# A change to a kernel

A Trainium2 kernel in raw Bass. Each change is traced through the code before it is run; then its result is given, and at the end why.

## The inputs

The reference program's inputs, by name, type and shape:

~~~text
x: float32 [128, 128, 64]
adj: float32 [128, 128, 128]
nodemask: float32 [128, 128]
L0_gnn_W1: float32 [128, 192]
L0_gnn_b1: float32 [192]
L0_gnn_W2: float32 [192, 64]
L0_gnn_b2: float32 [64]
L1_gnn_W0: float32 [64, 128]
L1_gnn_b0: float32 [128]
L1_gnn_W1: float32 [128, 128]
L1_gnn_b1: float32 [128]
L1_gnn_W2: float32 [128, 128]
L1_gnn_b2: float32 [128]
L1_gnn_Wout: float32 [128, 64]
L1_gnn_bout: float32 [64]
L2_gnn_weight: float32 [64, 64]
L2_gnn_bias: float32 [64]
L2_gnn_gamma: float32 [64]
L2_gnn_beta: float32 [64]
L3_gnn_t: float32 []
L3_gnn_W1: float32 [128, 64]
L3_gnn_b1: float32 [64]
L3_gnn_W2: float32 [64, 64]
L3_gnn_b2: float32 [64]
L3_gnn_E1: float32 [128, 64]
L3_gnn_be1: float32 [64]
L3_gnn_E2: float32 [64, 1]
L3_gnn_be2: float32 [1]
~~~

## The kernel

This version passes the check below. Parts that the changes do not touch are left out, as marked.

~~~python
import concourse.bass as bass
from concourse import mybir
from contextlib import ExitStack
F32 = mybir.dt.float32
F16 = mybir.dt.float16
I32 = mybir.dt.int32
ALU = mybir.AluOpType
ACT = mybir.ActivationFunctionType
AX = mybir.AxisListType
def gnn_stack_kernel(nc, a, out):
    B, N, F = a["x"].shape
    H = a["L0_gnn_W2"].shape[0]
    D1 = a["L1_gnn_W0"].shape[1]
    GS = 4
    NG = B // GS
    NI = NG // 2
    SU = 4
    SC = 2 * SU
    SS = 3
    SB = 2
    SW = 256
    MAXR = -(-N // SC)
    MINC = 2
    NC = MAXR - MINC
    MAXC = MAXR
    DIV, SH = 21846, 16
    EPS = 1e-5
    KEY = 257.0
    XC = 512
# ... lines 30 to 32 left out
    with ctx:
        def sb(name, shape, dt=F32):
            return ctx.enter_context(nc.sbuf_tensor(name, shape, dt))
        def sem(name):
            return ctx.enter_context(nc.semaphore(name))
        x = sb("x_all", [N, B * F])
        adjT = sb("adjT_all", [N, B * N])
        ident = sb("ident", [N, N])
        ident16 = sb("ident16", [N, N], F16)
        rankw = sb("rankw", [N, N], F16)
        ones16 = sb("ones16", [N, N], F16)
        ones = sb("ones", [N, N])
        key_i = sb("key_i", [N, MAXC + 1], I32)
        slot_key = sb("slot_key", [N, MAXC + 1])
        before16 = sb("before16", [N, N], F16)
        row_i = sb("row_i", [N, N], I32)
        row16 = sb("row16", [N, N], F16)
        row_slots = sb("row_slots", [N, N], F16)
        cand_i = sb("cand_i", [N, NC], I32)
        cand = sb("cand", [N, NC])
        eps_col = sb("eps_col", [N, 1])
        w1a = sb("w1a", [F, H])
        w1b = sb("w1b", [F, H])
        wac = sb("wac", [F + 1, 2 * H])
        wmax = sb("wmax", [N, 1])
        wmax_all = sb("wmax_all", [N, 1])
        wexp = sb("wexp", [N, 1])
        wscale = sb("wscale", [N, 1])
        unscale = sb("unscale", [N, 1])
# ... lines 62 to 70 left out
        l2w = sb("l2w", [2 * F, 2 * F])
# ... lines 72 to 74 left out
        l3wa = sb("l3wa", [2 * F, 2 * F])
        l3wb = sb("l3wb", [2 * F, 2 * F])
        l3wd = sb("l3wd", [F, F])
        l3b1 = sb("l3b1", [2 * F, 1])
        l3w2 = sb("l3w2", [2 * F, 2 * F])
        l3b2 = sb("l3b2", [N, F])
        nm_in = sb("nm_in", [B, N])
        nm = sb("nm", [N, B])
        rcnt = sb("rcnt", [N, 1])
        cnt_col = sb("cnt_col", [N, 1])
        bn6 = sb("bn6", [N, B, 6])
        var = sb("var", [N, B])
        dif = sb("dif", [N, B])
        msum = sb("msum", [N, B])
        std = sb("std", [N, B])
        rstd = sb("rstd", [N, B])
        nmr = sb("nmr", [N, B])
# ... lines 92 to 132 left out
        hT0 = sb("hT0", [F + 1, 2, GS * N])
# ... lines 134 to 137 left out
        hm2 = sb("hm2", [N, 2, 2 * N])
        hmTa = sb("hmTa", [N, 2, N])
        hmTb = sb("hmTb", [H - N + 1, 2, GS * N])
        SLOT = (1, 2, 4, 5)
# ... lines 142 to 147 left out
        slots = ctx.enter_context(nc.psum_tensor("slot_banks", [N, 4 * 512], F32))
        bank = [slots[:, n * 512:(n + 1) * 512] for n in range(4)]
        bank += [ctx.enter_context(nc.psum_tensor(f"bank{n}", [N, 512], F32)) for n in range(4, 8)]
        adj_v = a["adj"].rearrange("b i j -> i b j")
        x_v = a["x"].rearrange("b n f -> n b f")
        out_v = out.rearrange("b n f -> n b f")
        x3 = x[:, :].rearrange("p (b f) -> p b f", f=F)
        ds = bass.ds
        s_w0 = sem("layer0_weights_loaded")
        s_w = sem("later_weights_loaded")
        s_x = [sem(f"x_loaded{n}") for n in range(4)]
        s_adj = [sem(f"adj_loaded{p}") for p in range(2)]
        s_const = sem("constants_made")
        s_pstep = sem("pool_setup_step")
        s_vstep = sem("vector_setup_step")
        s_wmax = sem("weight_max_ready")
        s_wall = sem("weight_max_spread")
        s_nmT = sem("nodemask_transposed")
        s_nm = sem("nodemask_copied")
        s_cnt = sem("nodemask_counted")
        s_bn = sem("layernorm_stats_made")
        s_lnstep = sem("layernorm_step")
        s_var64 = sem("variances_ready")
        s_std = sem("std_ready")
        s_rstd = sem("rstd_ready")
        s_ln = sem("layernorm_scales_ready")
# ... lines 174 to 177 left out
        loads0 = [
# ... lines 179 to 184 left out
        loads = [
# ... lines 186 to 197 left out
            (l3w2[0:F, 0:F], a["L3_gnn_W2"]), (l3w2[F:2 * F, F:2 * F], a["L3_gnn_W2"]),
            (l3b2[:, :], spread(a["L3_gnn_b2"], F)),
        ]
        ALL_W0 = 16 * len(loads0)
        ALL_W = 16 * len(loads)
# ... lines 203 to 334 stand in the diff
        s_rank = sem("ranks_made")
        s_rs = sem("ranks_copied")
# ... lines 337 to 348 left out
        s_hostT = sem("host_ranks_copied")
        s_rs2 = sem("host_slot_ranks_made")
        s_h = sem("h_normalised")
        s_hTp = sem("h_transposed")
        s_hT = sem("h_transpose_copied")
# ... lines 354 to 376 left out
        def known(v):
            return isinstance(v, int)
        def pe_adj(pe, g, p, use):
            pe.wait_ge(s_adj[p], use * 16 + 16)
            pe.wait_ge(s_hostT, g)
            for q in range(GS):
                last = nc.tensor.transpose(pA3[:, q * N:(q + 1) * N], adj_in[:, p, q * N:(q + 1) * N], ident[:, :])
            last.then_inc(s_adjTp, 1)
        def pe_h(pe, g):
            for q in range(GS):
                last = nc.tensor.transpose(pH[0:F, q * N:(q + 1) * N], h0[:, q * F:(q + 1) * F], ident[:, :])
# ... lines 388 to 395 stand in the diff
            pe.wait_ge(s_mask, g + 1)
            pe.wait_ge(s_host, g)
            for q in range(GS):
                last = nc.tensor.matmul(pSmall[:, q:q + 1], mask[:, p, q * N:(q + 1) * N], ones16[:, 0:1],
                                        start=True, stop=True)
            last.then_inc(s_dc, 1)
# ... lines 402 to 405 left out
        def pe_first_rows(pe, g):
            pe.wait_ge(s_n, g + 1)
            nc.tensor.matmul(pSmall[:, 0:GS], before16[:, :], pieces[:, :], start=True, stop=True).then_inc(s_st, 1)
# ... lines 409 to 414 left out
        def pe_host_ranks(pe, g, p):
# ... lines 416 to 420 left out
            for q in range(GS):
                cols = slice(q * N, (q + 1) * N)
                nc.tensor.matmul(pA3[:, cols], rankT[:, cols], host[:, p, cols], start=False, stop=(q == GS - 1))
            for q in range(GS):
                cols = slice(q * N, (q + 1) * N)
                last = nc.tensor.matmul(pH[:, cols], host[:, p, cols], ident16[:, :], start=True, stop=True)
            last.then_inc(s_hr, 1)
        def pe_ac(pe, b, g, p, q):
            pe.wait_ge(s_hT, g + 1)
            pe.wait_ge(s_hi, b)
            if not (known(b) and b < 4):
                pe.wait_ge(s_hmT, b - 3)
            nc.tensor.matmul(pAC[:, 0:2 * H], hT0[:, p, q * N:(q + 1) * N], wac[:, :], start=True, stop=True)\
              .then_inc(s_AC, 1)
        def pe_transpose_sum(pe, b, g, p, q):
            pe.wait_ge(s_hm, b + 1)
            pe.wait_ge(s_hostT, g + 1)
# ... lines 438 to 449 left out
            nc.tensor.matmul(pT[:, N:2 * N], hm2[:, q % 2, N:2 * N], part, start=False, stop=True).then_inc(s_T, 1)
# ... lines 451 to 532 left out
        def act_adj(act, g, p):
            act.wait_ge(s_adjTp, g + 1)
            nc.scalar.activation(adjT[:, ds(g * (GS * N), GS * N)], pA3[:, :], ACT.Copy)
            nc.scalar.activation(sgn[:, :], pA3[:, :], ACT.Sign).then_inc(s_sg, 1)
            act.wait_ge(s_sg, g + 1)
            nc.scalar.activation(mask[:, p, :], sgn[:, :], ACT.Relu).then_inc(s_mask, 1)
# ... lines 539 to 541 left out
        def act_h(act, g):
            act.wait_ge(s_hTp, g)
            for q in range(GS):
                last = nc.scalar.activation(h0[:, q * F:(q + 1) * F], x[:, ds((g * GS + q) * F, F)], ACT.Relu,
                                            bias=nmr[:, ds(g * GS + q, 1)], scale=rstd[:, ds(g * GS + q, 1)])
            last.then_inc(s_h, 1)
        def act_rank(act, g, p, first, count):
            act.wait_ge(s_rank, g + 1)
            for t in range(first, first + count):
                last = nc.scalar.activation(rs[:, p, :, t, :], pA3[:, :].rearrange("p (q j) -> p q j", q=GS),
                                            ACT.Copy, bias=-float(t))
            if first + count == SC:
                last.then_inc(s_rs, 1)
        def act_rank_nodes(act, g):
            act.wait_ge(s_rkT, g + 1)
            act.wait_ge(s_first, g + 1)
            for q in range(GS):
                cols = slice(q * N, (q + 1) * N)
                last = nc.scalar.activation(rankT[:, cols], pA3[:, cols], ACT.Identity, bias=shift[:, q:q + 1])
            last.then_inc(s_rankT, 1)
        def act_host_ranks(act, g, p):
            act.wait_ge(s_hr, g + 1)
            nc.scalar.activation(ranks2, pA3[:, :], ACT.Copy)
            nc.scalar.activation(hostT[:, p, :], pH[:, :], ACT.Copy, scale=-1.0).then_inc(s_hostT, 1)
        def act_host_slots(act, g, p):
            act.wait_ge(s_hostT, g + 1)
            for t in range(SS):
                last = nc.scalar.activation(rs2[:, p, :, t, :], ranks2.rearrange("p (q j) -> p q j", q=GS),
                                            ACT.Copy, bias=-float(t))
            last.then_inc(s_rs2, 1)
        def act_degrees(act, g, p, updates):
            act.wait_ge(s_rank, g + 1)
            if updates is not None:
                act.wait_ge(s_W2, updates)
            nc.scalar.activation(hmTb[F:F + 1, p, :], pDeg[F:F + 1, :], ACT.Copy).then_inc(s_deg, 1)
# ... lines 577 to 603 left out
        def act_sum(act, b, p, q):
            act.wait_ge(s_T, b + 1)
            nc.scalar.activation(hmTa[:, q % 2, :], pT[:, 0:N], ACT.Copy, scale=unscale[:, 0:1])
            nc.scalar.activation(hmTb[0:H - N, p, q * N:(q + 1) * N], pT[0:H - N, N:2 * N], ACT.Copy,
                                 scale=unscale[0:H - N, 0:1]).then_inc(s_hmT, 1)
# ... lines 609 to 679 left out
        def dve_difference(dve, pos, old):
            at, at_old = (dve.snap(r, min_val=0, max_val=CH) for r in (pos, old))
            nc.vector.tensor_tensor(onediff[:, ds(at, CH)], onehot[:, ds(at, CH)], onehot[:, ds(at_old, CH)],
                                    ALU.subtract).then_inc(s_D, 1)
        def dve_half(k, q):
            sums = acc[:, q, :].rearrange("p (t h) -> p t h", t=SU)
            nc.vector.scalar_tensor_tensor(out=sums, in0=unit((q + k) % 2, 0, SU), scalar=0.0, in1=sums,
                                           op0=ALU.min, op1=ALU.add).then_inc(s_free[k], 1)
        def dve_slots(dve, b, g, u, q, regs, halfway, middle, beside, summed, late):
# ... lines 689 to 705 left out
            if not (known(b) and b == B - 1):
                g1, p1, q1 = group_of(b, g, u, q, -1)
# ... lines 708 to 724 left out
        def dve_update(dve, b):
# ... lines 726 to 728 left out
            nc.vector.tensor_tensor(xb, pU, xb, ALU.add).then_inc(s_x0, 1)
# ... lines 730 to 736 left out
        def pool_sum(pool, b, g, q, total, first):
# ... lines 738 to 747 left out
            nc.gpsimd.tensor_tensor(acc[:, q, 0:2 * H], acc[:, q, 0:2 * H], acc[:, q, 2 * H:4 * H], ALU.add)
            shared = acc2[:, q % 2, :]
            nc.gpsimd.tensor_tensor(shared[:, 0:H], shared[:, 0:H], shared[:, H:2 * H], ALU.add).then_inc(s_half, 1)
            pool.wait_ge(s_half, b + 1)
            nc.gpsimd.tensor_tensor(hm2[:, q % 2, 0:H], shared[:, 0:H], shared[:, 2 * H:3 * H], ALU.add).then_inc(s_hm, 1)
# ... lines 753 to 758 stand in the diff
                        load_adj(sp, 2 * i + p, p)
            @block.tensor
            def _(pe):
                regs = [pe.alloc_register(f"pe_{r}")
                        for r in ("own_chunk", "own_chunk_before", "onehot_place", "difference")]
# ... lines 764 to 780 stand in the diff
                            pe_ac(pe, b + 2, *group_of(b, g, u, q, -2))
                    def halfway():
                        if nxt is not None:
                            if q == 0:
                                pe_adj(pe, nxt, p, use)
                            if q == 1:
                                pe.wait_ge(s_h, nxt + 1)
# ... lines 788 to 796 left out
                    def between():
                        if not (known(b) and b < 1):
                            pe_transpose_sum(pe, b - 1, *group_of(b, g, u, q, 1))
                        if nxt is not None:
                            if q == 0:
                                if not (known(b) and b < 2):
                                    pe.wait_ge(s_x0, b - 1)
                                pe_degrees(pe, nxt, p)
# ... lines 805 to 809 left out
                pe_transpose_sum(pe, B - 1, NG - 1, 1, 3)
                pe_update(pe, B - 2, NG - 1, 1, 2)
# ... lines 812 to 829 stand in the diff
                        act_seed(act, b, q)
                    if q == 0 and not (known(g) and g == 0):
                        act_host_slots(act, g, u)
                    if not (known(b) and b + 2 >= B):
                        act_ac(act, b + 2, (q + 2) % GS)
                    if nxt is not None and q == 0:
                        act_adj(act, nxt, p)
                    if not (known(b) and b + 1 >= B):
                        act_pads(act, b + 1, *group_of(b, g, u, q, -1))
                    if nxt is not None:
                        if q == 1:
                            act_hT(act, nxt, p)
                            act_rank(act, nxt, p, 0, SC // 2)
                        if q == 2:
                            act_rank(act, nxt, p, SC // 2, SC // 2)
# ... lines 845 to 850 stand in the diff
                        act_sum(act, b - 1, *group_of(b, g, u, q, 1)[1:])
                    if nxt is not None and q == 3:
                        act_host_ranks(act, nxt, p)
                all_iterations(act, step)
                act_shared(act, B - 1, 3)
# ... lines 856 to 877 stand in the diff
                    def halfway():
                        if not (known(b) and b < 2):
# ... lines 880 to 899 left out
                    def late():
                        if nxt is not None:
                            if q == 0:
                                dve_rows(dve, nxt)
                            if q == 1:
# ... lines 905 to 910 stand in the diff
                    dve_update(dve, b)
                    dve_updated_stats(dve, b)
                dve.wait_ge(s_x0, B)
# ... lines 914 to 919 stand in the diff
                pool_low(pool, 0, 0)
                pool_low(pool, 1, 1)
                def step(b, g, u, q, nxt, p, use):
                    if not (known(b) and b + 2 >= B):
                        pool_low(pool, b + 2, (q + 2) % GS)
                    pool_sum(pool, b, g, q, total, first)
                all_iterations(pool, step)
# ... lines 927 to 936 left out
        def norm_h1(u, b, q):
            ins = nc.scalar.activation(h1[:, u, q, 0:F], x[:, ds((b + q) * F, F)], ACT.Relu,
                                       bias=nmr[:, ds(b + q, 1)], scale=rstd[:, ds(b + q, 1)])
            if q == GS - 1:
                ins.then_inc(s_hn1[u], 1)
        def l1_bank(u, st):
            return bank[4 * u + (2 if st == ST - 1 else st % 2)]
        def norm_graph(s_done, u, b, q, last):
            ins = nc.scalar.activation(hn[:, u, SLOT[q] * F:(SLOT[q] + 1) * F], x[:, ds((b + q) * F, F)], ACT.Relu,
                                       bias=nmr[:, ds(b + q, 1)], scale=rstd[:, ds(b + q, 1)])
            if last:
                ins.then_inc(s_done, 1)
        def grp(u, i):
            return 2 * i + u
        with nc.Block() as block:
            @block.tensor
            def _(pe):
# ... lines 954 to 956 left out
                pe.wait_ge(s_w, ALL_W)
                pe.wait_ge(s_one, 1)
                with pe.Fori(0, NI) as i:
                    for st in range(ST):
                        for u in range(2):
# ... lines 962 to 969 left out
                            for q in range(GS if st != 1 else 0):
                                cols = slice(q * N, (q + 1) * N)
# ... lines 972 to 977 left out
                                elif st in (2, 4):
                                    w = l1w1 if st == 2 else l1w2
                                    last = nc.tensor.matmul(ps[:, cols], hid[:, u, cols], w[:, :], start=True, stop=True)
                                else:
                                    last = nc.tensor.matmul(ps[:, q * F:(q + 1) * F], hid[:, u, cols], l1wo[:, :],
                                                            start=True, stop=True)
# ... lines 984 to 991 stand in the diff
                def group_pair(i, more):
                    for st in range(ST):
                        for u in range(2):
                            ps = l1_bank(u, st)
                            if st in (0, 1, 3, 5):
                                act.wait_ge(s_p1[u], ST * i + st + 1)
                            if st == 0:
                                nc.scalar.activation(aggT[:, u, :], ps[0:F + 1, :], ACT.Copy).then_inc(s_c1[u], 1)
                            elif st in (1, 3, 5):
                                nc.scalar.activation(hid[:, u, :], ps[:, :], ACT.Relu).then_inc(s_c1[u], 1)
                            elif more:
                                for q in {2: (0,), 4: (1,), 6: (2, 3)}[st]:
                                    norm_h1(u, GS * grp(u, i + 1), q)
                with act.Fori(0, NI - 1) as i:
                    group_pair(i, True)
                group_pair(NI - 1, False)
            @block.gpsimd
            def _(pool):
                g = nc.gpsimd
                g.memset(h1[:, :, :, F:F + 1], 1.0).then_inc(s_one, 1)
                g.memset(hn[:, :, :], 0.0)
                with pool.Fori(0, NI) as i:
                    for u in range(2):
                        pool.wait_ge(s_p1[u], ST * i + ST - 1)
                        adj_g = adjT[:, ds(grp(u, i) * GS * N, GS * N)].rearrange("p (q j) -> p q j", q=GS)
                        g.tensor_tensor(adj_g, adj_g, ident[:, :].unsqueeze(1).broadcast_to([N, GS, N]), ALU.add)
# ... lines 1018 to 1024 stand in the diff
                def pair_stats(i, first, count):
                    for e in range(first, first + count):
                        last = stats(2 * GS * i + e)
                    return last
                def group_pair(i, before):
                    for st in (2, 4):
                        for u in range(2):
                            dve.wait_ge(s_p1[u], ST * i + st + 1)
                            bias = l1b1 if st == 2 else l1b2
                            nc.vector.tensor_tensor(
                                msg[:, u, :].rearrange("p (q d) -> p q d", q=GS),
                                l1_bank(u, st)[:, :].rearrange("p (q d) -> p q d", q=GS),
                                bias[:, :].unsqueeze(1).broadcast_to([N, GS, D1]), ALU.add).then_inc(s_c1[u], 1)
# ... lines 1038 to 1050 left out
                    for u in range(2):
                        dve.wait_ge(s_c1[u], ST * i + ST)
                        nc.vector.tensor_tensor(up3[u], up3[u],
                                                nm[:, ds(GS * grp(u, i), GS)].unsqueeze(2).broadcast_to([N, GS, F]),
                                                ALU.mult).then_inc(s_t1[u], 1)
                    for u in range(2):
                        xg = x[:, ds(GS * grp(u, i) * F, GS * F)]
                        dve.wait_ge(s_t1[u], 2 * i + 1)
                        nc.vector.tensor_tensor(xg, xg, upd[:, u, :], ALU.add).then_inc(s_t1[u], 1)
# ... lines 1060 to 1084 left out
        with nc.Block() as block:
            @block.tensor
            def _(pe):
# ... lines 1088 to 1109 left out
                            neighbours(*ahead)
                        product(i, u)
                neighbours(0, 0)
# ... lines 1113 to 1120 stand in the diff
                with act.Fori(0, NI - 1) as i:
                    for u in range(2):
                        act.wait_ge(s_agg2[u], i + 1)
                        for q in range(GS):
                            norm_graph(s_hn2[u], u, GS * grp(u, i + 1), q, q == GS - 1)
            @block.vector
# ... lines 1127 to 1133 stand in the diff
                def write_y(i, u):
                    b0 = GS * grp(u, i)
                    dve.wait_ge(s_lin2[u], i + 1)
                    v.tensor_tensor(y[:, ds(b0 * F, GS * F)].rearrange("p (q f) -> p q f", q=GS),
                                    bank[4 * u + 1][:, 0:GS * F].rearrange("p (q f) -> p q f", q=GS),
                                    l2b[:, :].unsqueeze(1).broadcast_to([N, GS, F]), ALU.add).then_inc(s_y2[u], 1)
# ... lines 1140 to 1158 left out
                m0, q0, m1, q1 = (bn6[:, :, k] for k in (1, 2, 4, 5))
# ... lines 1160 to 1162 left out
                v.tensor_tensor(var[:, :], q0, q1, ALU.add).then_inc(s_sq, 1)
                dve.wait_ge(s_sq, 2)
                v.tensor_tensor(dif[:, :], dif[:, :], msum[:, :], ALU.add).then_inc(s_sq, 1)
                dve.wait_ge(s_sq, 3)
                v.scalar_tensor_tensor(out=ss[:, :], in0=dif[:, :], scalar=F / 2.0, in1=var[:, :],
                                       op0=ALU.mult, op1=ALU.add).then_inc(s_sq, 1)
# ... lines 1169 to 1197 left out
        def normalise(eng, ops, k):
            with eng.Fori(0, NXC // 2) as n:
                c = 2 * n + k
                ops.tensor_tensor(g3(yc(c)), g3(yc(c)), per_graph(ss, c), ALU.mult).then_inc(s_y[k], 1)
        def centre(eng, ops, k):
            with eng.Fori(0, NXC // 2) as n:
                c = 2 * n + k
                ops.tensor_tensor(g3(yc(c)), g3(yc(c)), per_feature(stat[:, 1, :]), ALU.subtract).then_inc(s_d[k], 1)
        with nc.Block() as block:
            @block.tensor
            def _(pe):
                for c in range(NXC):
                    pe.wait_ge(s_y[c % 2], c // 2 + 1)
                    last = nc.tensor.matmul(bank[0][0:GX, :], nm[:, c * GX:(c + 1) * GX], y[:, c * XC:(c + 1) * XC],
                                            start=(c == 0), stop=(c == NXC - 1))
                last.then_inc(s_ms, 1)
                pe.wait_ge(s_blk, 1)
                nc.tensor.matmul(bank[1][:, :], ones[0:GX, :], blk, start=True, stop=True).then_inc(s_tot, 1)
                for c in range(NXC):
                    pe.wait_ge(s_dq, c + 1)
                    nc.tensor.matmul(bank[2][0:GX, :], nm[:, c * GX:(c + 1) * GX], tmp[:, 2 + c % 2, :],
                                     start=(c == 0), stop=(c == NXC - 1)).then_inc(s_dms, 1)
                pe.wait_ge(s_blk, 2)
                nc.tensor.matmul(bank[3][:, :], ones[0:GX, :], blk, start=True, stop=True).then_inc(s_tot, 1)
            @block.vector
            def _(dve):
                v = nc.vector
                steps = [0]
                def settled(ins):
                    steps[0] += 1
                    ins.then_inc(s_vb, 1)
                    dve.wait_ge(s_vb, steps[0])
# ... lines 1230 to 1235 left out
                v.tensor_tensor(blk, bank[0][0:GX, :], block_mask, ALU.mult).then_inc(s_blk, 1)
                dve.wait_ge(s_tot, 1)
                settled(v.tensor_reduce(stat[:, 0, :], bank[1][:, :].rearrange("p (g f) -> p f g", f=F), AX.X, ALU.add))
                v.tensor_scalar(stat[:, 1, :], stat[:, 0, :], rcnt[:, :], None, ALU.mult).then_inc(s_mean, 1)
# ... lines 1240 to 1242 left out
                v.tensor_tensor(blk, bank[2][0:GX, :], block_mask, ALU.mult).then_inc(s_blk, 1)
# ... lines 1244 to 1249 left out
                def scale(c):
                    v.tensor_tensor(g3(yc(c)), g3(yc(c)), per_feature(stat[:, 5, :]), ALU.mult).then_inc(s_ya, 1)
# ... lines 1252 to 1258 left out
                for c in range(NXC):
                    if c + AHEAD < NXC:
                        scale(c + AHEAD)
                    if c % 2 == 0:
                        dve.wait_ge(s_yc, c + 1)
                        v.tensor_tensor(xc(c), xc(c), yc(c), ALU.add).then_inc(s_xn[0], 1)
                    if c >= 1:
# ... lines 1266 to 1272 stand in the diff
                for c in range(NXC):
                    act.wait_ge(s_d[c % 2], c // 2 + 1)
                    if c >= 2:
                        act.wait_ge(s_dms, c - 1)
                    act.activation(tmp[:, 2 + c % 2, :], yc(c), ACT.Square).then_inc(s_dq, 1)
                act.wait_ge(s_vb, 5)
                act.activation(stat[:, 4, :], stat[:, 3, :], ACT.Sqrt, bias=eps_col[:, 0:1]).then_inc(s_var, 1)
                for c in range(NXC):
                    act.wait_ge(s_yb, c + 1)
                    for b in range(c * GX, (c + 1) * GX):
# ... lines 1283 to 1289 stand in the diff
                g.memset(block_mask, 1.0).then_inc(s_cutmask, 1)
                pool.wait_ge(s_cutmask, 1)
                g.affine_select(out=block_mask, in_=block_mask, compare_op=ALU.is_ge, fill=0.0,
                                base=0, pattern=[[1, XC]], channel_multiplier=-F).then_inc(s_cutmask, 1)
                pool.wait_ge(s_cutmask, 2)
                g.affine_select(out=block_mask, in_=block_mask, compare_op=ALU.is_ge, fill=0.0,
                                base=F - 1, pattern=[[-1, XC]], channel_multiplier=F).then_inc(s_cutmask, 1)
# ... lines 1297 to 1300 left out
                def shift_chunk(c):
                    pool.wait_ge(s_ya, c + 1)
                    g.tensor_tensor(g3(yc(c)), g3(yc(c)), per_feature(beta[:, :]), ALU.add).then_inc(s_yb, 1)
                for c in range(AHEAD):
                    shift_chunk(c)
                for c in range(NXC):
                    if c + AHEAD < NXC:
                        shift_chunk(c + AHEAD)
                    if c % 2 == 1:
                        pool.wait_ge(s_yc, c + 1)
                        g.tensor_tensor(xc(c), xc(c), yc(c), ALU.add).then_inc(s_xn[1], 1)
# ... lines 1312 to 1320 left out
        with nc.Block() as block:
            @block.tensor
            def _(pe):
# ... lines 1324 to 1358 left out
                pairs(pe, pair)
                product(NI - 1, 1)
# ... lines 1361 to 1367 stand in the diff
                def pair(i, more):
                    for u in range(2):
                        if more:
                            act.wait_ge(s_agg3[u], i + 1)
                            for q in range(GS):
                                norm_graph(s_hn3[u], u, GS * grp(u, i + 1), q, q == GS - 1)
                        act.wait_ge(s_lin3[u], i + 1)
                        nc.scalar.activation(hid[:, u, 0:2 * N], bank[4 * u + 1][:, 0:2 * N], ACT.Tanh,
                                             bias=l3b1[:, 0:1]).then_inc(s_tanh[u], 1)
                with act.Fori(0, NI - 1) as i:
                    pair(i, True)
                pair(NI - 1, False)
            @block.vector
            def _(dve):
                v = nc.vector
                def copy_sums(i, u):
                    dve.wait_ge(s_agg3[u], i + 1)
                    v.tensor_copy(msg[:, u, :], bank[4 * u][:, :]).then_inc(s_aggs3[u], 1)
                def update(i, u):
                    if not (known(i) and i == 0):
                        dve.wait_ge(s_out[u], 16 * i)
                    v.tensor_tensor(upd[:, u, :].rearrange("p (q f) -> p q f", q=GS),
                                    x[:, ds(GS * grp(u, i) * F, GS * F)].rearrange("p (q f) -> p q f", q=GS),
                                    l3b2[:, :].unsqueeze(1).broadcast_to([N, GS, F]), ALU.add).then_inc(s_xb[u], 1)
# ... lines 1392 to 1406 left out
            def _(sp):
                with sp.Fori(0, NI) as i:
                    for u in range(2):
                        sp.wait_ge(s_new[u], i + 1)
                        sp.dma_start(out_v[:, ds(GS * grp(u, i), GS), :],
                                     upd[:, u, :].rearrange("p (q f) -> p q f", q=GS)).then_inc(s_out[u], 16)
                for u in range(2):
                    sp.wait_ge(s_out[u], 16 * NI)
# ... lines 1415 to 1435 left out
~~~

## The check

Each version is built for the chip and then run in the instruction-level simulator with its race detector on. The run must end, and the outputs must be finite and agree with the reference within bounds. A version can fail by a data race, a semaphore race, a deadlock, NaN or inf, wrong values, a read of memory that it has not written, or a refusal by the build. The simulator fills memory that was never written with NaN and refuses most reads of bytes that still belong to an earlier tile.

## Change 1, to the kernel above

~~~diff
--- before.py
+++ after.py
@@ -203,132 +203,35 @@
         def load_adj(eng, g, p):
             eng.dma_start(adj_in[:, p, :].rearrange("i (b j) -> i b j", j=N), adj_v[:, ds(GS * g, GS), :])\
                .then_inc(s_adj[p], 16)
-        def layernorm_std(act, n):
+        every = slice(0, B)
+        halves = (slice(0, B // 2), slice(B // 2, B))
+        def layernorm_std(act, n, cols=every):
             act.wait_ge(s_var64, n)
-            nc.scalar.activation(std[:, :], var[:, :], ACT.Sqrt, bias=eps_col[:, 0:1], scale=1.0 / F)\
+            nc.scalar.activation(std[:, cols], var[:, cols], ACT.Sqrt, bias=eps_col[:, 0:1], scale=1.0 / F)\
               .then_inc(s_std, 1)
-        def layernorm_scales(dve, n):
+        def layernorm_var(dve, n, cols=every):
             v = nc.vector
-            m0, q0, m1, q1 = (bn6[:, :, k] for k in (1, 2, 4, 5))
-            v.tensor_tensor(msum[:, :], m0, m1, ALU.add)
-            v.tensor_tensor(dif[:, :], m0, m1, ALU.subtract)
-            v.tensor_tensor(var[:, :], q0, q1, ALU.add).then_inc(s_lnstep, 1)
+            m0, q0, m1, q1 = (bn6[:, cols, k] for k in (1, 2, 4, 5))
+            v.tensor_tensor(msum[:, cols], m0, m1, ALU.add)
+            v.tensor_tensor(dif[:, cols], m0, m1, ALU.subtract)
+            v.tensor_tensor(var[:, cols], q0, q1, ALU.add).then_inc(s_lnstep, 1)
             dve.wait_ge(s_lnstep, 2 * n - 1)
-            v.scalar_tensor_tensor(out=dif[:, :], in0=dif[:, :], scalar=F / 4.0, in1=dif[:, :],
+            v.scalar_tensor_tensor(out=dif[:, cols], in0=dif[:, cols], scalar=F / 4.0, in1=dif[:, cols],
                                    op0=ALU.mult, op1=ALU.mult).then_inc(s_lnstep, 1)
             dve.wait_ge(s_lnstep, 2 * n)
-            v.tensor_tensor(var[:, :], var[:, :], dif[:, :], ALU.add).then_inc(s_var64, 1)
+            v.tensor_tensor(var[:, cols], var[:, cols], dif[:, cols], ALU.add).then_inc(s_var64, 1)
+        def layernorm_rstd(dve, n, cols=every):
+            v = nc.vector
             dve.wait_ge(s_std, n)
-            v.reciprocal(rstd[:, :], std[:, :]).then_inc(s_rstd, 1)
+            v.reciprocal(rstd[:, cols], std[:, cols]).then_inc(s_rstd, 1)
             dve.wait_ge(s_rstd, n)
-            v.scalar_tensor_tensor(out=nmr[:, :], in0=msum[:, :], scalar=-0.5, in1=rstd[:, :],
+            v.scalar_tensor_tensor(out=nmr[:, cols], in0=msum[:, cols], scalar=-0.5, in1=rstd[:, cols],
                                    op0=ALU.mult, op1=ALU.mult).then_inc(s_ln, 1)
+        def layernorm_scales(dve, n):
+            layernorm_var(dve, n)
+            layernorm_rstd(dve, n)
         def stats(b):
             return nc.vector.bn_stats(bn6[:, ds(b, 1), :].rearrange("p a t -> p (a t)"), x[:, ds(b * F, F)])
-        with nc.Block() as block:
-            @block.sync
-            def _(sp):
-                load_adj(sp, 0, 0)
-                for n in range(4):
-                    sp.dma_start(x3[:, 32 * n:32 * n + 32, :], x_v[:, 32 * n:32 * n + 32, :]).then_inc(s_x[n], 16)
-                load_adj(sp, 1, 1)
-                for dst, src in loads:
-                    sp.dma_start(dst, src).then_inc(s_w, 16)
-            @block.gpsimd
-            def _(pool):
-                g = nc.gpsimd
-                g.memset(ident[:, :], 0.0)
-                g.memset(ident16[:, :], 0.0)
-                g.memset(before16[:, :], 1.0)
-                g.memset(rankw[:, :], 1.0).then_inc(s_pstep, 1)
-                pool.wait_ge(s_pstep, 1)
-                for m in (ident, ident16):
-                    g.affine_select(out=m[:, :], in_=m[:, :], compare_op=ALU.not_equal, fill=1.0,
-                                    base=0, pattern=[[-1, N]], channel_multiplier=1)
-                g.affine_select(out=before16[:, :], in_=before16[:, :], compare_op=ALU.is_gt, fill=0.0,
-                                base=0, pattern=[[1, N]], channel_multiplier=-1)
-                g.affine_select(out=rankw[:, :], in_=rankw[:, :], compare_op=ALU.is_ge, fill=0.0,
-                                base=0, pattern=[[1, N]], channel_multiplier=-1).then_inc(s_pstep, 1)
-                pool.wait_ge(s_pstep, 2)
-                g.affine_select(out=rankw[:, :], in_=rankw[:, :], compare_op=ALU.not_equal, fill=KEY,
-                                base=0, pattern=[[-1, N]], channel_multiplier=1)
-                g.memset(ones16[:, :], 1.0)
-                g.memset(hm2[:, :, H:2 * N], 0.0)
-                g.memset(ones[:, :], 1.0)
-                g.memset(eps_col[:, :], EPS)
-                g.iota(row_i[:, :], pattern=[[1, N]], base=0, channel_multiplier=0)
-                g.iota(cand_i[:, :], pattern=[[1, NC]], base=MINC, channel_multiplier=0)
-                g.iota(key_i[:, :], pattern=[[SC, MAXC + 1]], base=int(KEY), channel_multiplier=0)\
-                 .then_inc(s_const, 1)
-                pool.wait_ge(s_wmax, 1)
-                g.partition_all_reduce(wmax_all[:, :], wmax[:, :], N, bass.bass_isa.ReduceOp.max)\
-                 .then_inc(s_wall, 1)
-            @block.scalar
-            def _(act):
-                for dst, src in loads0:
-                    act.dma_start(dst, src).then_inc(s_w0, 16)
-                act.wait_ge(s_const, 1)
-                layernorm_std(act, 1)
-            @block.tensor
-            def _(pe):
-                pe.wait_ge(s_const, 1)
-                pe.wait_ge(s_w0, ALL_W0)
-                nc.tensor.transpose(bank[0][:, 0:N], nm_in[:, :], ident[:, :]).then_inc(s_nmT, 1)
-                pe.wait_ge(s_nm, 1)
-                nc.tensor.matmul(bank[1][:, 0:B], ones[:, :], nm[:, :], start=True, stop=True).then_inc(s_cnt, 1)
-            @block.vector
-            def _(dve):
-                v = nc.vector
-                steps = [0]
-                def settled(ins):
-                    steps[0] += 1
-                    ins.then_inc(s_vstep, 1)
-                    dve.wait_ge(s_vstep, steps[0])
-                v.memset(wmax[:, :], 0.0)
-                v.memset(row_slots[:, :], 0.0)
-                v.memset(hT0[F:F + 1, :, :], 1.0)
-                for m in (l3wa, l3w2):
-                    v.memset(m[0:F, F:2 * F], 0.0)
-                    v.memset(m[F:2 * F, 0:F], 0.0)
-                for m in (l2w, l3wb):
-                    v.memset(m[0:F, 0:F], 0.0)
-                    v.memset(m[F:2 * F, F:2 * F], 0.0)
-                v.memset(wac[F:F + 1, H:2 * H], 0.0)
-                def x_stats(n):
-                    dve.wait_ge(s_x[n], 16)
-                    for b in range(n * B // 4, (n + 1) * B // 4):
-                        last = stats(b)
-                    last.then_inc(s_bn, 1)
-                x_stats(0)
-                x_stats(1)
-                dve.wait_ge(s_w0, ALL_W0)
-                settled(v.tensor_tensor(wac[0:F, 0:H], w1a[:, :], w1b[:, :], ALU.add))
-                v.tensor_copy(wac[0:F, H:2 * H], w1b[:, :])
-                settled(v.tensor_scalar(wac[:, 0:H], wac[:, 0:H], -1.0, None, ALU.mult))
-                v.tensor_reduce(wmax[0:F + 1, :], wac[:, :], AX.X, ALU.max, apply_absolute_value=True)\
-                 .then_inc(s_wmax, 1)
-                x_stats(2)
-                dve.wait_ge(s_nmT, 1)
-                v.tensor_copy(nm[:, :], bank[0][:, 0:B]).then_inc(s_nm, 1)
-                dve.wait_ge(s_cnt, 1)
-                settled(v.tensor_reduce(cnt_col[:, :], bank[1][:, 0:B], AX.X, ALU.add))
-                v.reciprocal(rcnt[:, :], cnt_col[:, :])
-                dve.wait_ge(s_wall, 1)
-                settled(v.tensor_scalar(wmax_all[:, :], wmax_all[:, :], 2.0 ** -60, None, ALU.max))
-                settled(v.tensor_scalar(wexp[:, :].bitcast(I32), wmax_all[:, :].bitcast(I32), 0x7F800000, None,
-                                        ALU.bitwise_and))
-                v.tensor_scalar(unscale[:, :], wexp[:, :], -(2.0 ** -8), None, ALU.mult)
-                settled(v.reciprocal(wscale[:, :], wexp[:, :]))
-                settled(v.tensor_scalar(wscale[:, :], wscale[:, :], 2.0 ** 8, None, ALU.mult))
-                settled(v.tensor_scalar(wac[:, :], wac[:, :], wscale[0:F + 1, :], None, ALU.mult))
-                dve.wait_ge(s_const, 1)
-                v.tensor_copy(slot_key[:, :], key_i[:, :])
-                v.tensor_copy(row16[:, :], row_i[:, :])
-                v.tensor_scalar(row_slots[0:1, :], row_i[0:1, :], -float(SS), None, ALU.mult)
-                v.tensor_scalar(cand[:, :], cand_i[:, :], float(SC), None, ALU.mult)
-                x_stats(3)
-                dve.wait_ge(s_bn, 4)
-                layernorm_scales(dve, 1)
         s_adjTp = sem("adj_transposed")
         s_sg = sem("sign_made")
         s_mask = sem("mask_made")
@@ -388,8 +291,6 @@
             last.then_inc(s_hTp, 1)
         def pe_rank(pe, g, p):
             pe.wait_ge(s_mask, g + 1)
-            if known(g) and g == 0:
-                pe.wait_ge(s_hT, 1)
             nc.tensor.matmul(pA3[:, :], rankw[:, :], mask[:, p, :], start=True, stop=True)
             nc.tensor.matmul(pDeg[:, :], ones16[:, :], mask[:, p, :], start=True, stop=True).then_inc(s_rank, 1)
         def pe_degrees(pe, g, p):
@@ -753,6 +654,12 @@
         with nc.Block() as block:
             @block.sync
             def _(sp):
+                load_adj(sp, 0, 0)
+                for n in range(4):
+                    sp.dma_start(x3[:, 32 * n:32 * n + 32, :], x_v[:, 32 * n:32 * n + 32, :]).then_inc(s_x[n], 16)
+                load_adj(sp, 1, 1)
+                for dst, src in loads:
+                    sp.dma_start(dst, src).then_inc(s_w, 16)
                 with sp.Fori(1, NI) as i:
                     for p in range(2):
                         sp.wait_ge(s_adjTp, 2 * i + p - 1)
@@ -764,17 +671,23 @@
                 pe.reg_mov(regs[0], 0)
                 pe.reg_mov(regs[2], 0)
                 pe.reg_mov(regs[3], 0)
-                pe.wait_ge(s_h, 1)
+                pe.wait_ge(s_const, 1)
                 pe_adj(pe, 0, 0, 0)
-                pe_h(pe, 0)
+                pe_degrees(pe, 0, 0)
                 pe_rank(pe, 0, 0)
-                pe_degrees(pe, 0, 0)
-                pe_ac(pe, 0, 0, 0, 0)
                 pe_sum_rows(pe, 0)
-                pe_ac(pe, 1, 0, 0, 1)
+                pe.wait_ge(s_w0, ALL_W0)
+                nc.tensor.transpose(bank[0][:, 0:N], nm_in[:, :], ident[:, :]).then_inc(s_nmT, 1)
                 pe_first_rows(pe, 0)
                 pe_rank_nodes(pe, 0, 0)
+                pe.wait_ge(s_nm, 1)
+                nc.tensor.matmul(bank[1][:, 0:B], ones[:, :], nm[:, :], start=True, stop=True).then_inc(s_cnt, 1)
                 pe_host_ranks(pe, 0, 0)
+                pe.wait_ge(s_h, 1)
+                pe.wait_ge(s_hostT, 1)
+                pe_h(pe, 0)
+                pe_ac(pe, 0, 0, 0, 0)
+                pe_ac(pe, 1, 0, 0, 1)
                 def step(b, g, u, q, nxt, p, use):
                     def first_done():
                         if not (known(b) and b + 2 >= B):
@@ -812,18 +725,24 @@
                 pe_update(pe, B - 1, NG - 1, 1, 3)
             @block.scalar
             def _(act):
+                for dst, src in loads0:
+                    act.dma_start(dst, src).then_inc(s_w0, 16)
+                act.wait_ge(s_const, 1)
+                nc.scalar.activation(std[:, 0:1], eps_col[:, 0:1], ACT.Sqrt)
+                act_adj(act, 0, 0)
+                act_rank(act, 0, 0, 0, SC)
+                act_degrees(act, 0, 0, None)
+                act_rank_nodes(act, 0)
+                act_host_ranks(act, 0, 0)
+                act_host_slots(act, 0, 0)
+                layernorm_std(act, 1, halves[0])
+                act.wait_ge(s_ln, 1)
                 act_h(act, 0)
-                act_adj(act, 0, 0)
                 act_hT(act, 0, 0)
                 act_h(act, 1)
-                act_rank(act, 0, 0, 0, SC)
-                act_degrees(act, 0, 0, None)
                 act_ac(act, 0, 0)
                 act_ac(act, 1, 1)
                 act_pads(act, 0, 0, 0, 0)
-                act_rank_nodes(act, 0)
-                act_host_ranks(act, 0, 0)
-                act_host_slots(act, 0, 0)
                 def step(b, g, u, q, nxt, p, use):
                     if not (known(b) and b == 0):
                         act_shared(act, b - 1, (q + 3) % GS)
@@ -845,6 +764,10 @@
                             act_degrees(act, nxt, p, None if known(nxt) and nxt < 2 else GS * nxt - GS)
                         if q == 3:
                             act_rank_nodes(act, nxt)
+                    if known(b) and b == 0:
+                        layernorm_std(act, 2, halves[1])
+                    if known(b) and b == GS - 1:
+                        act.wait_ge(s_ln, 2)
                     if q == 3 and not (known(g) and g + 2 >= NG):
                         act_h(act, g + 2)
                     if not (known(b) and b < 1):
@@ -856,22 +779,76 @@
                 act_sum(act, B - 1, 1, 3)
             @block.vector
             def _(dve):
+                v = nc.vector
+                steps = [0]
+                def settled(ins):
+                    steps[0] += 1
+                    ins.then_inc(s_vstep, 1)
+                    dve.wait_ge(s_vstep, steps[0])
+                v.memset(wmax[:, :], 0.0)
+                v.memset(row_slots[:, :], 0.0)
+                v.memset(hT0[F:F + 1, :, :], 1.0)
+                for m in (l3wa, l3w2):
+                    v.memset(m[0:F, F:2 * F], 0.0)
+                    v.memset(m[F:2 * F, 0:F], 0.0)
+                for m in (l2w, l3wb):
+                    v.memset(m[0:F, 0:F], 0.0)
+                    v.memset(m[F:2 * F, F:2 * F], 0.0)
+                settled(v.memset(wac[F:F + 1, H:2 * H], 0.0))
+                def x_stats(n):
+                    dve.wait_ge(s_x[n], 16)
+                    for b in range(n * B // 4, (n + 1) * B // 4):
+                        last = stats(b)
+                    last.then_inc(s_bn, 1)
                 regs = [dve.alloc_register(f"dve_{r}")
                         for r in ("own_chunk", "own_chunk_before", "onehot_place", "onehot_place_before", "later_chunks")]
                 dve.reg_mov(regs[0], 0)
                 dve.reg_mov(regs[2], 0)
+                dve.wait_ge(s_const, 1)
+                v.tensor_copy(slot_key[:, :], key_i[:, :])
+                v.tensor_copy(row16[:, :], row_i[:, :])
+                v.tensor_scalar(row_slots[0:1, :], row_i[0:1, :], -float(SS), None, ALU.mult)
+                settled(v.tensor_scalar(cand[:, :], cand_i[:, :], float(SC), None, ALU.mult))
                 dve_rows(dve, 0)
                 dve_full(dve, 0)
                 dve_count_full(dve, 0)
                 dve_own(dve, 0)
                 dve_left(dve, 0)
                 dve_pieces(dve, 0, 0)
+                x_stats(0)
+                dve.wait_ge(s_w0, ALL_W0)
+                settled(v.tensor_tensor(wac[0:F, 0:H], w1a[:, :], w1b[:, :], ALU.add))
+                v.tensor_copy(wac[0:F, H:2 * H], w1b[:, :])
+                settled(v.tensor_scalar(wac[:, 0:H], wac[:, 0:H], -1.0, None, ALU.mult))
+                v.tensor_reduce(wmax[0:F + 1, :], wac[:, :], AX.X, ALU.max, apply_absolute_value=True)\
+                 .then_inc(s_wmax, 1)
+                dve.wait_ge(s_nmT, 1)
+                v.tensor_copy(nm[:, :], bank[0][:, 0:B]).then_inc(s_nm, 1)
                 dve_first_rows(dve, 0, 0)
                 dve_from_first(dve, 0, 0)
                 dve_past_last(dve, 0)
                 dve_host_rows(dve, 0, 0)
+                x_stats(1)
+                dve.wait_ge(s_cnt, 1)
+                settled(v.tensor_reduce(cnt_col[:, :], bank[1][:, 0:B], AX.X, ALU.add))
+                v.reciprocal(rcnt[:, :], cnt_col[:, :])
+                dve.wait_ge(s_wall, 1)
+                settled(v.tensor_scalar(wmax_all[:, :], wmax_all[:, :], 2.0 ** -60, None, ALU.max))
+                settled(v.tensor_scalar(wexp[:, :].bitcast(I32), wmax_all[:, :].bitcast(I32), 0x7F800000, None,
+                                        ALU.bitwise_and))
+                v.tensor_scalar(unscale[:, :], wexp[:, :], -(2.0 ** -8), None, ALU.mult)
+                settled(v.reciprocal(wscale[:, :], wexp[:, :]))
+                settled(v.tensor_scalar(wscale[:, :], wscale[:, :], 2.0 ** 8, None, ALU.mult))
+                settled(v.tensor_scalar(wac[:, :], wac[:, :], wscale[0:F + 1, :], None, ALU.mult))
+                dve.wait_ge(s_bn, 2)
+                layernorm_var(dve, 1, halves[0])
+                layernorm_rstd(dve, 1, halves[0])
                 dve.wait_ge(s_rs, 1)
                 dve_onehot(dve, rs[:, 0, 0, :, :], 0, regs[2])
+                x_stats(2)
+                x_stats(3)
+                dve.wait_ge(s_bn, 4)
+                layernorm_var(dve, 2, halves[1])
                 dve.wait_ge(s_n, 1)
                 dve.reg_load(regs[4], chunks[0:1, 0:1])
                 def step(b, g, u, q, nxt, p, use):
@@ -905,6 +882,8 @@
                                 dve_pieces(dve, nxt, p)
                             if q == 2:
                                 dve_from_first(dve, nxt, p)
+                        if known(b) and b == 0:
+                            layernorm_rstd(dve, 2, halves[1])
                     dve_slots(dve, b, g, u, q, regs, halfway, middle, beside, summed, late)
                 all_iterations(dve, step, prefetch_back_edge=True)
                 for b in range(B - 2, B):
@@ -914,6 +893,33 @@
                 stats(B - 1).then_inc(s_bn0, 1)
             @block.gpsimd
             def _(pool):
+                g = nc.gpsimd
+                g.memset(ident[:, :], 0.0)
+                g.memset(ident16[:, :], 0.0)
+                g.memset(before16[:, :], 1.0)
+                g.memset(rankw[:, :], 1.0).then_inc(s_pstep, 1)
+                pool.wait_ge(s_pstep, 1)
+                for m in (ident, ident16):
+                    g.affine_select(out=m[:, :], in_=m[:, :], compare_op=ALU.not_equal, fill=1.0,
+                                    base=0, pattern=[[-1, N]], channel_multiplier=1)
+                g.affine_select(out=before16[:, :], in_=before16[:, :], compare_op=ALU.is_gt, fill=0.0,
+                                base=0, pattern=[[1, N]], channel_multiplier=-1)
+                g.affine_select(out=rankw[:, :], in_=rankw[:, :], compare_op=ALU.is_ge, fill=0.0,
+                                base=0, pattern=[[1, N]], channel_multiplier=-1).then_inc(s_pstep, 1)
+                pool.wait_ge(s_pstep, 2)
+                g.affine_select(out=rankw[:, :], in_=rankw[:, :], compare_op=ALU.not_equal, fill=KEY,
+                                base=0, pattern=[[-1, N]], channel_multiplier=1)
+                g.memset(ones16[:, :], 1.0)
+                g.memset(hm2[:, :, H:2 * N], 0.0)
+                g.memset(ones[:, :], 1.0)
+                g.memset(eps_col[:, :], EPS)
+                g.iota(row_i[:, :], pattern=[[1, N]], base=0, channel_multiplier=0)
+                g.iota(cand_i[:, :], pattern=[[1, NC]], base=MINC, channel_multiplier=0)
+                g.iota(key_i[:, :], pattern=[[SC, MAXC + 1]], base=int(KEY), channel_multiplier=0)\
+                 .then_inc(s_const, 1)
+                pool.wait_ge(s_wmax, 1)
+                g.partition_all_reduce(wmax_all[:, :], wmax[:, :], N, bass.bass_isa.ReduceOp.max)\
+                 .then_inc(s_wall, 1)
                 total = pool.alloc_register("pool_differences")
                 first = pool.alloc_register("pool_next_difference")
                 pool.reg_mov(total, 0)
@@ -984,8 +990,8 @@
                             last.then_inc(s_p1[u], 1)
             @block.scalar
             def _(act):
-                layernorm_std(act, 2)
-                act.wait_ge(s_ln, 2)
+                layernorm_std(act, 3)
+                act.wait_ge(s_ln, 3)
                 for u in range(2):
                     for q in range(GS):
                         norm_h1(u, GS * u, q)
@@ -1018,7 +1024,7 @@
             @block.vector
             def _(dve):
                 dve.wait_ge(s_bn0, 1)
-                layernorm_scales(dve, 2)
+                layernorm_scales(dve, 3)
                 dve.wait_ge(s_w, ALL_W)
                 nc.vector.tensor_tensor(l3wa[0:F, 0:F], l3wa[0:F, 0:F], l3wd[:, :], ALU.subtract)
                 nc.vector.tensor_tensor(l3wa[F:2 * F, F:2 * F], l3wa[F:2 * F, F:2 * F], l3wb[F:2 * F, 0:F], ALU.subtract)
@@ -1113,8 +1119,8 @@
                 pairs(pe, pair)
             @block.scalar
             def _(act):
-                layernorm_std(act, 3)
-                act.wait_ge(s_ln, 3)
+                layernorm_std(act, 4)
+                act.wait_ge(s_ln, 4)
                 for u in range(2):
                     for q in range(GS):
                         norm_graph(s_hn2[u], u, GS * u, q, q == GS - 1)
@@ -1127,7 +1133,7 @@
             def _(dve):
                 v = nc.vector
                 dve.wait_ge(s_bn1, NI)
-                layernorm_scales(dve, 3)
+                layernorm_scales(dve, 4)
                 def copy_sums(i, u):
                     dve.wait_ge(s_agg2[u], i + 1)
                     v.tensor_copy(msg[:, u, 0:2 * N], bank[4 * u][:, 0:2 * N]).then_inc(s_aggs2[u], 1)
@@ -1266,7 +1272,7 @@
                         chunk_stats(c - 1)
                 chunk_stats(NXC - 1)
                 dve.wait_ge(s_bn2, NXC)
-                layernorm_scales(dve, 4)
+                layernorm_scales(dve, 5)
             @block.scalar
             def _(act):
                 act.activation(ss[:, :], ss[:, :], ACT.Sqrt).then_inc(s_nrm, 1)
@@ -1283,7 +1289,7 @@
                         yb = y[:, b * F:(b + 1) * F]
                         last = act.activation(yb, yb, ACT.Relu, scale=nm[:, b:b + 1])
                     last.then_inc(s_yc, 1)
-                layernorm_std(act, 4)
+                layernorm_std(act, 5)
             @block.gpsimd
             def _(pool):
                 g = nc.gpsimd
@@ -1361,7 +1367,7 @@
             @block.scalar
             def _(act):
                 nc.scalar.activation(std[:, 0:1], eps_col[:, 0:1], ACT.Tanh)
-                act.wait_ge(s_ln, 4)
+                act.wait_ge(s_ln, 5)
                 for u in range(2):
                     for q in range(GS):
                         norm_graph(s_hn3[u], u, GS * u, q, q == GS - 1)
~~~

### Trace

1. Hunks in order.
 - `layernorm_std` gains `cols`. `layernorm_scales` splits into `layernorm_var` and `layernorm_rstd` over `std`, `var`, `dif`, `msum`, `rstd`, `nmr`.
 - The separate setup Block is removed.
 - `pe_rank` loses `pe.wait_ge(s_hT, 1)` for group 0.
 - SP takes the loads ahead of its loop.
 - The PE prologue is reordered: rank work first, `bank[0]` and `bank[1]` used for the node mask in the middle, `pe_h` and `pe_ac` last.
 - The ACT prologue takes `loads0`, a dummy Sqrt and `layernorm_std(act, 1, halves[0])`. Its step gains `layernorm_std(act, 2, halves[1])` at b = 0 and `s_ln` >= 2 at b = 3.
 - DVE takes the setup, interleaved with the group 0 work. Its `late` gains `layernorm_rstd(dve, 2, halves[1])`.
 - Pool takes the constants.
 - Later layers renumber 2, 3, 4 to 3, 4, 5.

2. Layernorm counts. `layernorm_var(n)` waits `s_lnstep` at 2n-1 and 2n and makes two increments: n=1 gives 1, 2; n=2 gives 3, 4; n=3 gives 5, 6; n=5 gives 9, 10. `s_var64`, `s_std`, `s_rstd` and `s_ln` each rise by one per n. Calls run 1, 2, 3, 4, 5 on DVE and on ACT, and the last block waits `s_ln` at 5. Every semaphore has one incrementing engine. The numbering holds.

3. Do the halves overlap? The x loads name 32 graphs four times, so B = 128 and the halves are 0..63 and 64..127. `layernorm_var(dve, 1, halves[0])` follows `s_bn` >= 2, which covers graphs 0..63; the second follows `s_bn` >= 4. ACT may read `var` columns 0..63 while DVE writes 64..127, which are different bytes. In-loop `dve_updated_stats` rewrites `bn6` only after the prologue has read both halves. `msum` of half 1 stays untouched until `layernorm_rstd(2)`. No overlap.

4. Who reads half 1 early? `act_h(g + 2)` first runs at b = 3 for group 2, graphs 8..11. The line `act.wait_ge(s_ln, 2)` precedes it, so every later `act_h`, including group 16 (graph 64), follows. Groups 0 and 1 use half 0 after `act.wait_ge(s_ln, 1)`. Their x slices come from `s_x[0]`, which DVE waited on before `s_ln` reached 1.

5. The dropped `s_hT` wait: can `pDeg` overwrite `pH`? The old wait suggests a shared bank. The new PE order is `pe_rank` (writes `pDeg`), later `pe_host_ranks` (writes `pH`), then `pe.wait_ge(s_hostT, 1)` and `pe_h`. ACT runs `act_degrees` (reads `pDeg`), then `act_rank_nodes` (`s_rankT`), then `act_host_ranks` (reads `pH`, `s_hostT`). The Trainium skill calls the ACT queue strict FIFO. The second product of `pe_host_ranks` follows the one using `rankT`, whose wait lies in lines 416 to 420, left out. `pe_h` is closed by the added `s_hostT` wait. The next `pDeg` write, for group 1, comes after `pe_ac`, which waited `s_hT` >= 1, so `pH` has been read.

6. `pA3` in the prologue: adj transposes, `s_adjTp`; ACT copies and signs, then `s_mask`; `pe_rank` waits `s_mask` >= 1. `act_rank` reads after `s_rank`. The handover to `pe_rank_nodes` is in left-out lines that the change leaves alone. `pe_adj` for group 1 waits `s_hostT` >= 1.

7. `bank[0]` and `bank[1]` are now used in the Block that also uses `slots`. Could a step write them while DVE still reads? The PE chain is `s_nmT`, DVE copy, `s_nm`, then the count into `bank[1]`, `s_cnt`. DVE reads `bank[1]` and settles it before `layernorm_rstd(1)` raises `s_ln`. ACT waits `s_ln` >= 1 before `act_h`, and PE waits `s_h` >= 1 before any step. So both PE and ACT slot work follow those reads. The bank-collision rule is met here.

8. Constants without the block barrier.
 - PE starts with `s_const` >= 1, which covers `ident`, `rankw`, `ones16`, `before16`, `ones`.
 - ACT waits it before reading `eps_col`; DVE waits it before `key_i`, `row_i`, `cand_i`.
 - `slot_key`, `row16` and `row_slots` precede a `settled` on `cand` in the same queue, and `dve_rows` follows.
 - `row_slots` is zeroed before the settled `wac` memset, so the row 0 write comes after it.

9. `wac`, `wscale`, `unscale`: the final scale is `settled` before `layernorm_var(1)`. PE reads `wac` in `pe_ac`, after `s_h`, after `s_ln`, so scaled values are seen. `act_sum` reads `unscale` later still. The `wac` row F, columns H:2H, is memset and settled before `wmax` is reduced, and the DMA into that row is covered by `s_w0`. `hT0` row F is set at the start of DVE, well before `pe_ac`. `hm2` is zeroed on Pool before `s_const`.

10. Prologue deadlock walk.
 - PE: adj, degrees (needs `s_mask`, `s_host` >= 0), rank, sum rows, `s_w0`, nm transpose, first rows (needs `s_n`), rank nodes, `s_nm`, count, host ranks, `s_h`.
 - DVE: rows through pieces (`s_n`), stats, `s_w0`, `s_wmax`, `s_nmT`, first rows, host rows, stats, `s_cnt`, `s_wall`, layernorm.
 - ACT: adj, rank, degrees, rank nodes (needs `s_first` from DVE), host ranks, host slots, std.
 
 `s_nmT` needs only loads and sum rows. `s_cnt` needs `s_nm`, already given. `s_wall` needs Pool, which needs only `s_wmax`. ACT's std follows `s_hr`, which needs `dve_host_rows`, issued before DVE's layernorm. No cycle in the printed waits.

11. Step 0: DVE `late` waits `s_std` >= 2. ACT reaches `layernorm_std(2)` after `act_adj(nxt)` and `act_pads(1)`; its `s_var64` >= 2 comes from the DVE prologue. `late` already holds `dve_rows(dve, nxt)`, which needs the mask that `act_adj` makes, so most of that dependence existed. The new part is `act_pads(1)`, whose waits are left out. Its prologue call for b = 0 needs no DVE step. `all_iterations` is also left out; `known(nxt) and nxt < 2` and `known(b) and b < 4` point to constant first steps.

12. The dummy `std[:, 0:1]` Sqrt and the later `std` half 0 write are both on ACT, and between them `act_adj` waits for `s_sg`, raised by an activation that follows the dummy, and DVE reads after `s_std`. `act_h(1)` waits `s_hTp` >= 1 before rewriting `h0`. `pe_ac(1)` waits `s_hi` >= 1, from `act_ac(0)`, which needs nothing behind it. In Pool's body `g` names the engine, while `step` takes its own `g`, so nothing clashes.

13. SP: the moved loads keep their order, and the loop's first `s_adjTp` >= 1 still guards slot 0. `s_w` is awaited as a total in layer 1.

14. Weighing: no printed line yields a fault. The riskiest new access is the node mask in the slot banks, closed by `act.wait_ge(s_ln, 1)` with `pe.wait_ge(s_h, 1)`. What remains is a possible cycle through unseen `act_pads` or `pe_host_ranks` waits. The forecast is a pass.

Verdict before the run: it passes the check (chance of passing: 77 in 100).

### Result

The version passed the check.

## Why change 1 passed

A near version failed with a data race:

~~~text
RaceCondition: Single-core race (core 0)
WRITE(row_slots) without proper synchronization with prior op WRITE(row_slots) which is DVE instruction #2, but this WRITE is only synchronized with DVE instructions through #0.
Prior Instruction I-5947 : DVE Memset out=[dt.uint32@row_slots_set:[[64, 128], [1, 64]]] mode=Const constant=0 
Current Instruction I-5963 : DVE TensorScalarPtr out=[dt.float16@row_slots_set:[[128, 1], [1, 128]]] in=[dt.int32@row_i_set:[[128, 1], [1, 128]], -3] op0=AluOpType.mult reverse0=False op1=AluOpType.bypass reverse1=False apply_transpose=False is_tensor_scalar_addr=False is_scalar_tensor_tensor=False is_tensor_tensor_scan=False negate_second_output=False 
~~~

From that version to this one:

~~~diff
--- before.py
+++ after.py
@@ -795,5 +795,5 @@
                     v.memset(m[0:F, 0:F], 0.0)
                     v.memset(m[F:2 * F, F:2 * F], 0.0)
-                v.memset(wac[F:F + 1, H:2 * H], 0.0)
+                settled(v.memset(wac[F:F + 1, H:2 * H], 0.0))
                 def x_stats(n):
                     dve.wait_ge(s_x[n], 16)
@@ -809,5 +809,5 @@
                 v.tensor_copy(row16[:, :], row_i[:, :])
                 v.tensor_scalar(row_slots[0:1, :], row_i[0:1, :], -float(SS), None, ALU.mult)
-                v.tensor_scalar(cand[:, :], cand_i[:, :], float(SC), None, ALU.mult)
+                settled(v.tensor_scalar(cand[:, :], cand_i[:, :], float(SC), None, ALU.mult))
                 dve_rows(dve, 0)
                 dve_full(dve, 0)
~~~

The easiest place to break was the DVE setup moved into the main Block. `v.memset(row_slots[:, :], 0.0)` zeroes the buffer, and `v.tensor_scalar(row_slots[0:1, :], row_i[0:1, :], -float(SS), None, ALU.mult)` rewrites row 0 of it. The only wait between them in the near version was `dve.wait_ge(s_const, 1)`, on Pool's work. The message says so: the second write to `row_slots` is synchronized with DVE "only ... through #0", while the memset is DVE instruction #2.

`settled(v.memset(wac[F:F + 1, H:2 * H], 0.0))` stands after the `row_slots` memset on the same queue; it increments `s_vstep` on completion and DVE waits for it, so the memsets before it are ordered ahead of the rewrite.

In the kernel before the change the same two lines were separated by several `settled` operations on `wac` and `wscale`; the change moved those after the rewrite.

The rule comes from the message: DVE program order alone does not order two writes to the same bytes. The Trainium skill's VectorE page supports it for a read after a write, measured stale without a semaphore; for write after write it gives no measurement.

The second `settled`, on `cand`, orders the setup writes before `dve_rows`; no run shows it missing alone.

On a chip. No chip run of this version is shown, and a pass in the simulator leaves that open.

The trace in hindsight. The forecast was right. Step 8 decided it: "`row_slots` is zeroed before the settled `wac` memset, so the row 0 write comes after it" names the pair and the line that the near version lacked. It treats it as one item among many, and step 14 ranks the node mask in the slot banks as the riskiest access instead.



Steps 5, 6, 10 and 11 rested on left-out lines (the waits in `pe_host_ranks`, `pe_rank_nodes` and `act_pads`, and the body of `all_iterations`), and step 5 partly on a guess that `pDeg` and `pH` share a bank. The pass settles the doubt in step 14 about a cycle through `act_pads` or `pe_host_ranks`, for the simulator only.

To carry over. When setup code moves between blocks or is reordered on VectorE, check each pair of writes to the same bytes for a semaphore wait that covers the earlier write, or an explicit drain, between them, since the waits that used to separate them may have moved away.
